# A change to a kernel

A Trainium2 kernel in raw Bass. Each change is traced through the code before it is run; then its result is given, and at the end why.

## The inputs

From the reference program:

~~~python
kernel_name = 'mk_gnn_resnorm_d2_gnn_r8_2a0757'
~~~

The reference program's inputs, by name, type and shape:

~~~text
x: float32 [12500, 128]
src: int32 [200000]
dst: int32 [200000]
edge_attr_128: float32 [200000, 128]
L0_gnn_W_l: float32 [128, 128]
L0_gnn_W_r: float32 [128, 128]
L0_gnn_att: float32 [4, 32]
L0_gnn_bias: float32 [128]
L0_gnn_ln_gamma: float32 [128]
L0_gnn_ln_beta: float32 [128]
L1_gnn_W1: float32 [128, 128]
L1_gnn_b1: float32 [128]
L1_gnn_W2: float32 [128, 128]
L1_gnn_b2: float32 [128]
~~~

## The kernel

This version passes the check below. Parts that the changes do not touch are left out, as marked.

~~~python
from contextlib import ExitStack
import concourse.bass as bass
from concourse import mybir
F32 = mybir.dt.float32
I32 = mybir.dt.int32
ALU = mybir.AluOpType
ACT = mybir.ActivationFunctionType
AX = mybir.AxisListType
P = 128
D = 128
H = 4
C = D // H
T = 8
G = P * T
U = 4
# ... lines 16 to 20 left out
DW = D + H
PITCH = 144
BIG = 2.0 ** 112
GAT_SLOPE, MLP_SLOPE, EPS = 0.2, 0.01, 1e-5
SOFT_LINKS = 5
EXTRA = 0
LAST = 2
# ... lines 28 to 40 stand in the diff
        at = a * (self.c // ring) + b
        return at if self.j is None else self.j * (a * (self.u // ring)) + at
    def at_least(self, n):
        return self.j is not None or self.c >= n
def node_loop(eng, pairs, stages):
    def steps(j, numbers):
        for c in numbers:
            for stage, lag in stages:
                if j is not None or 0 <= c - lag < pairs:
                    stage(Group(j, c - lag, UP))
    steps(None, range(UP))
# ... lines 52 to 74 stand in the diff
            n = max(hi - lo, 0) * width
            while len(pool) < used + n:
                pool.append(eng.alloc_register(f"{tag}_{len(pool)}"))
            regs, used = pool[used:used + n], used + n
            if n:
                eng.load(regs, table[0:1, bass.ds(lo * width if j is None else j * (U * width) + lo * width, n)])
            held.append((lo, width, regs))
        def near(k, g):
# ... lines 83 to 92 stand in the diff
    with eng.While(lambda: eng.snap(n) <= eng.snap(span[1])):
        body()
        eng.reg_add(n, n, 1)
def wait_alone(eng, waits, sem, value):
    eng.wait_ge(sem, value)
    eng.sem_inc(waits, 1)
class Chain:
    def __init__(self, eng, sem):
        self.eng, self.sem, self.base, self.n = eng, sem, 0, 0
    def at(self, base, n=0):
        self.base, self.n = base, n
# ... lines 104 to 106 left out
    def link(self, ins):
        self.mark(ins)
        self.eng.wait_ge(self.sem, self.base + self.n)
def build(nc, a, out, edges, groups, blocks):
    nodes, real = blocks * P, REAL
    pairs = blocks // 2
    assert groups % U == 0 and groups > U and pairs % UP == 0 and pairs > UP
    assert nodes - 2 * UP * P <= real <= nodes - SPAN
    assert edges % T == 0 and 0 < groups * G - edges < G
    ctx = ExitStack()
    with ctx:
        def sb(name, shape, dt=F32):
            return ctx.enter_context(nc.sbuf_tensor(name, shape, dt))
        def pb(name, shape):
            return ctx.enter_context(nc.psum_tensor(name, shape, F32))
        xl_table = nc.dram_tensor("xl_table", (nodes, DW), F32, kind="Internal").ap()
        xr_table = nc.dram_tensor("xr_table", (nodes + P, D), F32, kind="Internal").ap()
# ... lines 124 to 129 stand in the diff
        node_row = sb("node_row", [P, P])
        ids_i = sb("ids_i", [P, blocks], I32)
        node_id = sb("node_id", [P, blocks])
        w_lr = sb("w_lr", [P, 2 * D + H])
        w1, w2 = sb("w1", [P, D]), sb("w2", [P, D])
        att = sb("att", [P, D])
# ... lines 136 to 144 left out
        ends_i = sb("ends_i", [1, 2 * groups], I32)
# ... lines 146 to 148 left out
        spans = sb("spans", [1, 2 * groups], I32)
        starts = sb("starts", [1, groups + EXTRA + 2], I32)
        spots = groups // U + LAST
        homes = sb("homes", [1, spots + 2], I32)
# ... lines 153 to 155 left out
        src_idx = [sb(f"src_idx{s}", [P, T], I32) for s in range(U)]
        dst_near = [sb(f"dst_near{s}", [P, T + 2], I32) for s in range(U)]
        dst_row = [sb(f"dst_row{s}", [P, G + T], I32) for s in range(U)]
        xr_win = [sb(f"xr_win{s}", [P, D]) for s in range(U)]
        xr_more = sb("xr_more", [P, D])
        node_of = [sb(f"node_of{s}", [P, G]) for s in range(2)]
# ... lines 162 to 187 left out
        back = pT1[:, 3 * P:3 * P + 2 * H]
# ... lines 189 to 194 left out
        pool_waits, pe_waits, v_waits, sp_waits, act_waits = (
            nc.alloc_semaphore(n) for n in ("pool_waits", "pe_waits", "v_waits", "sp_waits", "act_waits"))
        sems = {}
        def S(name):
            if name not in sems:
                sems[name] = nc.alloc_semaphore(name)
            return sems[name]
# ... lines 202 to 208 left out
        xl_pair = xl_table.rearrange("(q p b) d -> q p b d", b=2, p=P)
        xl_again = xl_table[:, 0:D].rearrange("(q p b) d -> q p b d", b=2, p=P)
        x1_pair = x1_table.rearrange("(q p b) d -> q p b d", b=2, p=P)
        xr_pairs = xr_table[0:nodes, :].rearrange("(q p b) d -> q p b d", b=2, p=P)
        sums_blocks = sums_table[0:nodes, :].rearrange("(j q p b) k -> j p q b k", q=UP, b=2, p=P)
        def slots(t, width=D):
            flat = t[:, 0:G].bitcast(F32) if t in dst_row else \
                t[:, :, :].rearrange("p t d -> p (t d)") if len(t.shape) == 3 else t[:, :]
            return [flat[:, k:k + 2 * width].rearrange("p (b d) -> p b d", b=2)
                    for k in range(0, G - 2 * width + 1, 2 * width)]
        row_slots = slots(rows[0]) + slots(rows[1]) + slots(rows[2]) + slots(rows[3])
        ring_x, ring_a = row_slots[0:2 * R], row_slots[2 * R:3 * R]
        ring_b = (slots(edge_of[0]) + slots(edge_of[1]))[0:R]
        ring_w = (slots(edge_of[0], DW) + slots(edge_of[1], DW))[0:R]
# ... lines 223 to 232 left out
        with nc.Block() as block:
            @block.sync
            def _(sp):
                for t, n in ((w_lr[:, 0:D], "W_l"), (w_lr[:, DW:DW + D], "W_r")):
                    sp.dma_start(t, a[n]).then_inc(S("products_in"), 16)
                def load(q):
                    if q.at_least(2 * R):
                        sp.wait_ge(S("x_taken"), q.times(1, 1 - 2 * R))
                    s = q.c % (2 * R)
                    sp.dma_start(ring_x[s], x_pair[q.times(1)]).then_inc(S(f"x_in{s}"), 16)
# ... lines 243 to 248 left out
                node_loop(sp, pairs, [(load, 0), (store, 7)])
                for g in range(AHEAD):
                    sp.dma_start(src_idx[g][:, :], bass.AP(a["src"].tensor, g * G, [[T, P], [1, T]]))\
                      .then_inc(S(f"src_in0{g}"), 16)
# ... lines 253 to 256 left out
            def _(pool):
                pool.memset(ident[:, :], 0.0).then_inc(S("ident0"), 1)
                pool.wait_ge(S("ident0"), 1)
                pool.affine_select(out=ident[:, :], in_=ident[:, :], compare_op=ALU.not_equal, fill=1.0,
                                   base=0, pattern=[[-1, P]], channel_multiplier=1).then_inc(S("ident_ready"), 1)
                pool.iota(iota_i[:, :], pattern=[[1, P]], base=0, channel_multiplier=0).then_inc(S("iota_ready"), 1)
                pool.iota(ids_i[:, :], pattern=[[P, blocks]], base=0, channel_multiplier=1)\
                    .then_inc(S("iota_ready"), 1)
                def add_linear(q):
                    pool.wait_ge(S("self_summed"), q.times(1, 1))
                    e_of = e_self_pair[:, q.times(1)]
                    pool.tensor_tensor(e_of, e_of, ring_w[q.c % R][:, :, D:DW], ALU.add).then_inc(S("e_made"), 1)
                node_loop(pool, pairs, [(add_linear, 0)])
            @block.tensor
            def _(pe):
# ... lines 272 to 280 left out
                def product(q):
# ... lines 282 to 288 left out
                    for b in range(2):
                        ins = pe.matmul(lr_bank[q.c % 2][:, b, 0:DW + D], ring_a[q.c % R][:, b, :], w_lr[:, :],
# ... lines 291 to 296 left out
            def _(act):
# ... lines 298 to 302 left out
                ends = a["dst"][1:1 + groups * G].rearrange("(o g e) -> o g e", o=1, e=G)
                end_of = ends_i[:, :].rearrange("o (g k) -> o g k", k=2)
                with nc.allow_non_contiguous_dma(reason="one number of each group"):
                    act.dma_start(end_of[:, :, 0:1], ends[:, :, 0:1]).then_inc(S("ends_in"), 16)
                    act.dma_start(end_of[:, 0:groups - 1, 1:2], ends[:, 0:groups - 1, G - 1:G]).then_inc(S("ends_in"), 16)
# ... lines 308 to 310 left out
                act.dma_start(xr_table[nodes:nodes + P, :], win[:, 0:D]).then_inc(S("pad_out"), 16)
                for first in range(real, nodes, P):
                    n = min(P, nodes - first)
                    act.dma_start(x1_table[first:first + n, :], win[0:n, 0:D]).then_inc(S("pad_out"), 16)
# ... lines 315 to 319 left out
                def copy_out(q):
# ... lines 321 to 325 left out
                    act.activation(ring_w[s], lr_bank[q.c % 2][:, :, 0:DW], ACT.Copy).then_inc(S("xl_ready"), 1)
                    act.activation(xr_pair[:, q.times(1)], lr_bank[q.c % 2][:, :, DW:DW + D], ACT.Copy)\
# ... lines 328 to 335 left out
                act.wait_ge(S("pad_out"), 16 + 16 * -(-(nodes - real) // P))
                act.wait_ge(S("late_in"), 112)
            @block.vector
            def _(v):
# ... lines 340 to 351 left out
                link(v.tensor_reduce(w_lr[:, D:DW], att_part.rearrange("p (h c) -> p h c", h=H), AX.X, ALU.add))
                link(v.tensor_scalar(w_lr[:, D:DW], w_lr[:, D:DW], GAT_SLOPE, None, ALU.mult))
# ... lines 354 to 366 left out
                pair_of = [t[:, :].rearrange("o (g k) -> o g k", k=2) for t in (ends_i, spans)]
                link(v.tensor_copy(spans[:, :], ends_i[:, :]))
# ... lines 369 to 372 left out
                passed, limits, step_on = (prod[:, :, :].rearrange("p t d -> p (t d)")[0:1, k:k + groups + EXTRA] for k in (0, 256, 512))
# ... lines 374 to 378 left out
                v.tensor_scalar(starts[:, 1:groups + EXTRA], passed[:, 0:groups + EXTRA - 1], -float(nodes - P), -1.0,
                                ALU.max, ALU.mult)
                rest = starts[:, groups + EXTRA + 1:groups + EXTRA + 2]
                link(v.tensor_scalar(rest, passed[:, groups + EXTRA - 1:groups + EXTRA], float(real + P - 1), None, ALU.add))
                link(v.tensor_scalar(rest, rest, 7, None, ALU.arith_shift_right))
                link(v.tensor_scalar(starts[:, groups + EXTRA:groups + EXTRA + 1], passed[:, groups + EXTRA - 1:groups + EXTRA],
# ... lines 385 to 391 left out
                v.tensor_scalar(homes[:, 1:spots], passed[:, 0:spots - 1], -float(nodes - SPAN), -1.0, ALU.max, ALU.mult)
# ... lines 393 to 399 left out
                def hidden_self(q):
# ... lines 401 to 403 left out
                    r = lr_bank[q.c % 2][:, :, DW:DW + D]
# ... lines 405 to 415 left out
        end_phase(*[f"src_in0{g}" for g in range(AHEAD)])
        SET = 1864
        room = sums[:, :, :].rearrange("p b k -> p (b k)")
        msets = room[:, 3 * groups * T:3 * groups * T + (1 + LAST) * SET].rearrange("p (f w) -> p f w", w=SET)
        at_x, at_xl, at_sums, at_pair, at_tmp, at_stat = 0, 256, 520, 792, 808, 816
        at_agg, at_self, at_norm, at_out = 840, 1096, 1352, 1608
        def piece(k, at, width=2 * D):
            return msets[:, k, at:at + width]
# ... lines 424 to 426 left out
            return msets[:, k0:k1, at_sums:at_sums + 2 * WC].rearrange("p f (b k) -> p f b k", b=2)
        def pair_of_weights(k0, k1):
            return msets[:, k0:k1, at_pair:at_pair + 4 * H].rearrange("p f (k b) -> p f k b", k=2)
        flat_h = [t[:, :, :].rearrange("p t d -> p (t d)") for t in ph]
        sum_bank = [flat_h[1][:, 0:2 * D], flat_h[1][:, 0:2 * D], flat_h[0][:, 0:2 * D], pT1[:, 0:2 * D]]
        out_of_bank = [flat_h[1][:, 512:512 + 2 * D], flat_h[1][:, 512:512 + 2 * D], flat_h[0][:, 512:512 + 2 * D], pT2[:, 0:2 * D]]
# ... lines 433 to 438 stand in the diff
        def stats_at(k0, k1):
            return msets[:, k0:k1, at_stat:at_stat + 24].rearrange("p f (b s) -> p f b s", b=2)
        def merge_phase(g):
            return 0 if not g.at_least(1) else (g.c - 1) % U + 1
        def merge_of(g):
            return Group(g.j, (g.c - 1) // U, 1)
# ... lines 445 to 447 left out
        def left_over(eng, tag, body, left, size, span=None):
            n, n16 = eng.alloc_register(f"{tag}_n"), eng.alloc_register(f"{tag}_n16")
            if span is None:
                span = [eng.alloc_register(f"{tag}_start"), eng.alloc_register(f"{tag}_count")]
                eng.load(span, left)
            eng.reg_mov(n16, 16)
            def one_window():
                body(span[0], lambda: eng.snap(n, min_val=1, max_val=1 << 20), lambda: eng.snap(n16, min_val=1, max_val=1 << 20))
                eng.reg_add(span[0], span[0], size)
                eng.reg_add(n16, n16, 16)
            further_windows(eng, n, span, one_window)
        def add_up(pe, bank, parts):
            for k, part in enumerate(parts):
                ins = pe.matmul(bank, ident[:, :], part, start=(k == 0), stop=(k == len(parts) - 1))
# ... lines 462 to 504 left out
        def weighted(v, k):
# ... lines 506 to 509 left out
            own = piece(k, at_xl, 2 * DW).rearrange("p (b d) -> p b d", b=2)[:, :, 0:D]
# ... lines 511 to 542 left out
        def load_group(sp, g):
            s = g.c % U
            sp.wait_ge(S("dst_taken0"), g.times(1, 1))
            sp.dma_start(dst_near[s][:, :], bass.AP(a["dst"].tensor, g.times(G), [[T, P], [1, T + 2]]))\
              .then_inc(S(f"near_in0{s}"), 16)
            sp.dma_start(dst_row[s][:, 0:G + 2], bass.AP(a["dst"].tensor, g.times(G), [[0, P], [1, G + 2]]))\
              .then_inc(S(f"row_in0{s}"), 16)
        def load_sources(sp, g):
            s = g.c % U
            sp.wait_ge(S("src_taken0"), g.times(1, 2))
            sp.dma_start(src_idx[s][:, :], bass.AP(a["src"].tensor, g.times(G), [[T, P], [1, T]]))\
              .then_inc(S(f"src_in0{s}"), 16)
        with nc.Block() as block:
            @block.sync
# ... lines 557 to 562 stand in the diff
                def step(g, near):
                    if g.j is None and g.c >= groups:
                        return
                    if merge_phase(g) == 3:
                        m = merge_of(g)
                        sp.load([home], homes[0:1, bass.ds(m.times(1), 1)])
                        wait_alone(sp, sp_waits, S("e_out"), 16)
                        wait_alone(sp, sp_waits, S("m_residual"), m.times(1, 1))
                        load_rows(sp, home, 0, "m_rows_in")
                    s = g.c % U
                    load_group(sp, g)
                    span = near(g)
                    sp.dma_start(xr_win[s][:, :], window(span[0])).then_inc(S(f"xr_in{s}"), 16)
                    sp.reg_mov(base, span[0])
                    def further():
                        sp.reg_add(base, base, P)
                        sp.reg_add(n_more, n_more, 1)
                        wait_alone(sp, sp_waits, S("xr_more_used"), sp.snap(n_more, min_val=1, max_val=1 << 20))
                        sp.dma_start(xr_more[:, :], window(base)).then_inc(S("xr_more_in"), 16)
# ... lines 582 to 588 stand in the diff
                    load_rows(sp, last_homes[k], 1 + k, "last_rows_in")
                for s in range(BACK):
                    sp.wait_ge(S(f"rows_free0{s}"), groups // U + 1)
                    sp.dma_start(src_idx[s][:, :], bass.AP(a["src"].tensor, s * G, [[T, P], [1, T]]))\
# ... lines 593 to 606 stand in the diff
                                                 ("pe_n", "pe_n_hide", "pe_n_in", "pe_n_sum", "pe_n_win"))
                for r in (n_hide, n_in, n_sum, n_win):
                    pe.reg_mov(r, 0)
                count = lambda r: pe.snap(r, min_val=1, max_val=1 << 20)
                pe.sem_inc(S("xr_more_used"), 1)
                pe.sem_inc(S("node_more_used"), 1)
                pe.sem_inc(S("edge_more_used"), 1)
                pe.sem_inc(S("m_residual"), 1)
                def sources(g):
# ... lines 616 to 619 left out
                    for t in range(T):
                        pe.matmul(h[:, t, :], rows[s][:, t, 0:D], ident[:, :], start=(t % 4 == 0), stop=False,
# ... lines 622 to 654 left out
                def sum_up(g, span):
# ... lines 656 to 672 left out
                    if not (g.j is None and g.c + 2 >= groups):
# ... lines 674 to 685 left out
                for _ in range(24):
                    pe.matmul(pA[0][:, 0:P], ident[:, :], ident[:, :], start=True, stop=True)
                pe.matmul(pA[1][:, 256:512], ident[:, :], w_lr[:, 0:256], start=True, stop=True)
                def step(g, near):
                    more = not (g.j is None and g.c >= groups)
                    beyond = not (g.j is None and g.c + 1 >= groups)
                    if not g.at_least(1):
                        turn_pens(g).then_inc(S("first_turned"), 1)
                        sources(g)
                        targets(g, near(g))
                        attend(g)
                    if beyond:
                        sources(g + 1)
                    if more:
                        pe.wait_ge(S("run_ready"), g.times(1, 1))
                        run_h = by_head(run)
                        pe.transpose(pT1[0:H, 0:P], run_h[:, :, T - 1], ident[:, :])
                        pe.transpose(pT1[0:H, P:2 * P], run_h[:, :, 0], ident[:, :]).then_inc(S("ends_across"), 1)
                    if beyond:
                        targets(g + 1, near(g + 1))
                    if more:
                        wait_alone(pe, pe_waits, S("carry_ready"), g.times(1, 1))
                        pe.transpose(back[:, 0:H], carry_f[:, 0:P], ident[0:H, 0:H])
                        pe.transpose(back[:, H:2 * H], carry_b[:, 1:P + 1], ident[0:H, 0:H])\
                          .then_inc(S("carry_back"), 1)
                    if merge_phase(g) == 2:
                        merge_combine(merge_of(g), 0)
                    if g.at_least(1):
                        sum_up(g + -1, near(g + -1))
                    if beyond:
                        attend(g + 1)
                    if not g.at_least(1):
                        turn_pens(g + 1).then_inc(S("first_turned"), 1)
                    if g.at_least(1):
                        pick_last(g + -1)
                    if merge_phase(g) == 3:
                        merge_residual(merge_of(g), 0)
                sweep(pe, groups, step, spans)
            @block.scalar
            def _(act):
                n, n_win, n_out, node = (act.alloc_register(r) for r in ("act_n", "act_n_win", "act_n_out", "act_node"))
                act.reg_mov(n_win, 0)
                act.reg_mov(n_out, 0)
                count = lambda r: act.snap(r, min_val=1, max_val=1 << 20)
                home = act.alloc_register("act_home")
                act.sem_inc(S("x1_out"), 16)
                act.load([home], homes[0:1, 0:1])
# ... lines 733 to 737 left out
                def next_home(m):
                    act.load([home], homes[0:1, bass.ds(m.times(1, 1), 1)])
# ... lines 740 to 745 left out
                def merge_out(m, k, start):
# ... lines 747 to 750 left out
                    act.dma_start(at_rows(x1_table, act, start, D), piece(k, at_out)).then_inc(S("x1_out"), 16)
                zeros = bass.AP(sums_table.tensor, 0, [[WC, P], [P * WC, blocks + 1], [1, WC]])
                act.dma_start(zeros, win[:, :].unsqueeze(1).to_broadcast([P, blocks + 1, WC]))\
                   .then_inc(S("win_out"), 16)
                def relu(g):
                    for half, k in enumerate(range(0, T, 4)):
# ... lines 757 to 763 left out
                def keep(g, span, between):
                    def visit(k):
# ... lines 766 to 770 left out
                        if k == 0 and not (g.j is None and g.c + 2 >= groups):
# ... lines 772 to 775 left out
                        at = act.snap(node, min_val=0, max_val=nodes - 1)
                        act.dma_start(bass.AP(sums_table.tensor, at * WC, [[WC, P], [1, WC]]), win[:, :])\
# ... lines 778 to 794 left out
                def distance(g):
# ... lines 796 to 800 left out
                    ids = dst_row[s][:, 1:1 + G].rearrange("n (p t) -> n p t", t=T)
# ... lines 802 to 807 left out
                def step(g, near):
                    later = not (g.j is None and g.c + 2 >= groups)
                    if not g.at_least(1):
                        for first in (g, g + 1):
                            enlarge(first)
                            distance(first)
                            node_one_hot(first)
                        act.wait_ge(S("first_turned"), 1)
                        take_pens()
                        relu(g)
                    if merge_phase(g) == 1:
                        merge_load(merge_of(g))
                    if merge_phase(g) == 3:
                        merge_scale(merge_of(g), 0)
                    if not (g.j is None and g.c + 1 >= groups):
                        relu(g + 1)
                    if later:
                        distance(g + 2)
                    def exp_now():
                        if not (g.j is None and g.c >= groups):
                            exponentials(g)
                        if merge_phase(g) == 1:
                            merge_exp(merge_of(g), 0, 1)
                        if merge_phase(g) == 2:
                            guess(act, 0, 1, "m_a", merge_of(g).times(1, 1))
                        if merge_phase(g) == 4:
                            guess(act, 0, 1, "m_b", merge_of(g).times(1, 1))
                    if g.at_least(1):
                        keep(g + -1, near(g + -1), exp_now)
                    else:
                        exp_now()
                        act.wait_ge(S("first_turned"), 2)
                        take_pens()
                    if later:
                        node_one_hot(g + 2)
                        enlarge(g + 2)
                    if merge_phase(g) == 4:
                        merge_out(merge_of(g), 0, home)
                        next_home(merge_of(g))
# ... lines 847 to 854 left out
            def _(v):
# ... lines 856 to 860 left out
                for s in range(U):
                    v.sem_inc(S(f"rows_free0{s}"), 1)
# ... lines 863 to 872 left out
                def further_one_hots(g, span):
                    s = g.c % U
                    first, ids = first_node[:, s:s + 1], dst_row[s][:, 1:1 + G].rearrange("n (p t) -> n p t", t=T)
                    def further():
# ... lines 877 to 879 left out
                        v.tensor_scalar(first, first, float(P), None, ALU.add).then_inc(S("more_chain"), 1)
                        v.wait_ge(S("more_chain"), count(n_hide))
                        v.tensor_scalar(in_tiles(node_more), ids, first, None, ALU.is_equal).then_inc(S("node_more_made"), 1)
# ... lines 883 to 906 left out
                def weigh(g):
# ... lines 908 to 910 left out
                    v.tensor_tensor(heads[:, :, :, 0:C], rows[s][:, :, 0:D].rearrange("p t (h c) -> p t h c", h=H),
                                    weights.rearrange("p h t -> p t h").unsqueeze(3).to_broadcast([P, T, H, C]), ALU.mult)\
                     .then_inc(S(f"rows_free0{s}"), 1)
# ... lines 914 to 986 left out
                def clear_neighbours(m):
                    n = (blocks + 1) * P - m.c * clear if m.j is None else clear
                    v.tensor_copy(neigh_t[:, bass.ds(m.times(clear), min(n, clear))], zero[:, :].to_broadcast([P, min(n, clear)]))
                def step(g, near):
                    last = g + -1
                    more = not (g.j is None and g.c >= groups)
                    if not g.at_least(1):
                        prepare(g)
                        first_of(g)
                        first_of(g + 1)
                        further_one_hots(g, near(g))
                    if more:
                        maxima(g)
                    if not (g.j is None and g.c + 1 >= groups):
                        further_one_hots(g + 1, near(g + 1))
                    if g.at_least(1):
                        carry(last)
                    if more:
                        across(g)
                    if not (g.j is None and g.c + 2 >= groups):
                        first_of(g + 2)
                    if g.at_least(1):
                        edge_one_hot(last, near(last))
                    if not (g.j is None and g.c + 1 >= groups):
                        prepare(g + 1)
                    if more:
                        shift(g)
                    phase, m = merge_phase(g), merge_of(g)
                    if phase == 1:
                        merge_in(m, 0, 1)
                    if phase == 2:
                        merge_stats(m, 0, "m_a")
                    if phase == 3:
                        merge_gamma(m, 0)
                        clear_neighbours(m)
                    if phase == 4:
                        merge_stats(m, 0, "m_b")
                    if more:
                        weigh(g)
                    if phase == 1:
                        merge_weigh(m, 0, 1)
                    if phase == 2:
                        merge_root(m, 0, 1, "m_a")
                    if phase == 4:
                        merge_root(m, 0, 1, "m_b")
                sweep(v, groups, step, spans)
# ... lines 1033 to 1037 left out
        end_phase("last_rows_in", "last_sums_in", "x1_out", *[f"src_in1{s}" for s in range(BACK)])
        def of_last(at):
            return msets[:, 1:1 + LAST, at:at + 2 * D]
# ... lines 1041 to 1044 left out
        def row_of(k, at, b):
            return in_two(piece(k, at))[:, b, :]
        with nc.Block() as block:
            @block.tensor
            def _(pe):
# ... lines 1050 to 1056 left out
            def _(act):
                span = [act.alloc_register(f"act0l_{n}") for n in ("start", "count")]
                act.load(span, homes[:, spots:spots + 2])
# ... lines 1060 to 1063 left out
                for f in range(LAST):
                    wait_alone(act, act_waits, S("last_made"), 1 + f)
                    wait_alone(act, act_waits, S("x1_out"), 16 * (spots - LAST + 1 + f))
                    act.dma_start(at_rows(x1_table, act, act_last[f], D), piece(1 + f, at_out)).then_inc(S("x1_out"), 16)
                wait_alone(act, act_waits, S("x1_out"), 16 * spots + 16)
                n64 = act.alloc_register("act_n64")
                act.reg_mov(n64, 64)
                def rest_scales(start, n, n16):
                    load_rows(act, start, 0, "rest_rows_in")
                    load_sums(act, start, 0, "rest_rows_in")
                    wait_alone(act, act_waits, S("rest_rows_in"), act.snap(n64, min_val=64, max_val=1 << 20))
# ... lines 1075 to 1085 left out
                    act.dma_start(at_rows(x1_table, act, start, D), piece(0, at_out)).then_inc(S("rest_out"), 16)
# ... lines 1087 to 1089 left out
            def _(v):
                last = Chain(v, S("last_chain"))
                def inverse_root(tag, after):
# ... lines 1093 to 1098 left out
                    last.link(v.tensor_tensor(st[:, :, :, 11], st[:, :, :, 9], st[:, :, :, 9], ALU.mult))
                    last.link(v.scalar_tensor_tensor(st[:, :, :, 11], st[:, :, :, 11], -0.5, st[:, :, :, 8], ALU.mult, ALU.mult))
                    last.link(v.scalar_tensor_tensor(st[:, :, :, 9], st[:, :, :, 11], 1.5, st[:, :, :, 9], ALU.add, ALU.mult))
                v.wait_ge(S("last_sums_in"), 16 * LAST)
                weights_in(v, 1, 1 + LAST, last.link).then_inc(S("last_exp_in"), 1)
                v.wait_ge(S("last_exp"), 1)
                weights_out(v, 1, 1 + LAST, last.link)
                for k in range(1, LAST):
                    weighted(v, k)
                last.link(weighted(v, LAST))
                last.link(v.tensor_tensor(of_last(at_agg), of_last(at_agg), of_last(at_self), ALU.add))
                last.link(v.tensor_tensor(of_last(at_agg), of_last(at_agg), of_last(at_norm), ALU.add))
# ... lines 1111 to 1114 left out
                last.link(ins)
# ... lines 1116 to 1118 left out
                last.link(ins)
# ... lines 1120 to 1147 left out
        rooms = room
        dst_all = rooms[:, groups * T:2 * groups * T].bitcast(I32).rearrange("p (g t) -> p g t", t=T)
# ... lines 1150 to 1153 left out
        attr = [dst_row[s][:, 0:G].bitcast(F32).rearrange("p (t d) -> p t d", t=T) for s in range(U)]
# ... lines 1155 to 1159 left out
        out_slot = [relu_h[0][:, t, :] for t in range(2)]
        windows = groups + EXTRA
        left = starts[:, windows:windows + 2]
        def in_range(g, n):
            return g.j is not None or 0 <= g.c < n
        with nc.Block() as block:
# ... lines 1166 to 1171 stand in the diff
                def load(g, parts=P):
                    s = g.c % U
                    sp.wait_ge(S("neigh_summed"), g.times(1, 1))
                    if g.at_least(BACK):
                        sp.dma_start(src_idx[s][:, :], bass.AP(a["src"].tensor, g.times(G), [[T, P], [1, T]]))\
                          .then_inc(S(f"src_in1{s}"), 16)
                    src = bass.AP(a["edge_attr"].tensor, g.times(G * D), [[T * D, parts], [1, T * D]])
                    sp.dma_start(attr[s][0:parts].rearrange("p t d -> p (t d)"), src).then_inc(S(f"attr_in{s}"), 16)
                def load_window(k, start):
                    wait_alone(sp, sp_waits, S("x1_used"), k.times(1, 1))
                    sp.dma_start(x1_slot[k.c % U], rows_of(start)).then_inc(S(f"x1_in{k.c % U}"), 16)
                def step(g, near):
                    if in_range(g, groups):
# ... lines 1185 to 1204 stand in the diff
                pe.reg_mov(n_sum, 0)
                pe.sem_inc(S("neigh_summed"), U)
                def visit(bank, s, one_hot):
                    for k, m in enumerate((attr[s], rows[s][:, :, 0:D])):
                        for t in range(T):
                            ins = pe.matmul(bank, m[:, t, :], one_hot[:, t, :], start=(k == 0 and t == 0),
# ... lines 1211 to 1214 left out
                def sum_group(g, span):
                    s = g.c % U
                    def further():
                        pe.reg_add(n_sum, n_sum, 1)
                        pe.wait_ge(S("again_made"), pe.snap(n_sum, min_val=1, max_val=1 << 20))
# ... lines 1220 to 1225 left out
                    visit(banks[s], s, edge_buf[s]).then_inc(S("neigh_summed"), 1)
# ... lines 1227 to 1243 left out
                def step(g, near):
                    for stage, lag in ((across, 0), (up, 1), (down, 2)):
                        if in_range(g + -lag, windows):
                            stage(g + -lag)
                    if in_range(g, groups):
                        sum_group(g, near(0, g))
                walk(pe, "pe1", groups, step, BACK, EXTRA, [(spans, 2, 0, groups)])
# ... lines 1251 to 1259 left out
            def _(act):
                act.sem_inc(S("normed"), 1)
                act.sem_inc(S("rows_out"), 32)
                def out_rows(start):
                    at = act.snap(start, min_val=0, max_val=nodes - P)
                    return bass.AP(out.tensor, at * D, [[D, P], [1, D]])
# ... lines 1266 to 1286 left out
                def step(g, near):
                    if in_range(g, windows):
                        add_b1(g)
                    if in_range(g + -1, windows):
                        finish(g + -1, near(0, g + -1)[0])
                walk(act, "act1", groups, step, 1, EXTRA, [(starts, 1, 1, windows)])
                wait_alone(act, act_waits, S("rows_out"), 16 * windows + 32)
# ... lines 1294 to 1308 left out
            def _(v):
                n, at, n_sum = (v.alloc_register(r) for r in ("v1_n", "v1_at", "v1_n_sum"))
                v.reg_mov(n_sum, 0)
                count = lambda: v.snap(n_sum, min_val=1, max_val=1 << 20)
# ... lines 1313 to 1320 left out
                def nodes_from(first):
                    return neigh_t[:, bass.ds(v.snap(first, min_val=0, max_val=nodes - 1), P)]
# ... lines 1323 to 1325 left out
                def rel_of(g):
                    return rel_all[:, bass.ds(g.times(1), 1), :].rearrange("p g t -> p (g t)")
                def mark(g):
                    v.wait_ge(S("neigh_summed"), g.times(1, 1))
                    one_hot(edge_buf[g.c % U], rel_of(g)).then_inc(S("edge_made"), 1)
                def mark_further(g, span):
                    def further():
                        v.reg_add(n_sum, n_sum, 1)
                        v.reg_add(at, at, P)
# ... lines 1335 to 1338 left out
                        v.tensor_tensor(nodes_from(at), nodes_from(at), more_bank, ALU.add).then_inc(S("more_added"), 1)
# ... lines 1340 to 1342 left out
                    v.reg_mov(at, span[0])
                    further_windows(v, n, span, further)
                def add(g, span):
                    v.wait_ge(S("neigh_summed"), g.times(1, U + 1))
# ... lines 1347 to 1373 left out
                def step(g, near):
                    if in_range(g, groups):
                        mark(g)
                    if in_range(g + -2, windows):
                        leaky(g + -2)
                    if in_range(g + -3, windows):
                        stats(g + -3)
                        invert(g + -3)
                    if in_range(g + -LAG, groups):
                        add(g + -LAG, near(1, g + -LAG))
                    if in_range(g + -1, windows):
                        h_in(g + -1, near(2, g + -1)[0])
                    if in_range(g, groups):
                        mark_further(g, near(0, g))
                walk(v, "v1", groups, step, BACK, EXTRA, [(spans, 2, 0, groups), (spans, 2, LAG, groups), (starts, 1, 1, windows)])
# ... lines 1389 to 1404 left out
def kernel(**inputs):
# ... lines 1406 to 1409 left out
    src, dst = np.asarray(inputs["src"]), np.asarray(inputs["dst"])
    n, edges = x.shape[0], src.shape[0]
    blocks = -(-(n + 1) // (2 * UP * P)) * 2 * UP
    groups = -(-edges // (U * G)) * U
# ... lines 1414 to 1422 left out
    for name, of in (("W_l", "L0_gnn_W_l"), ("W_r", "L0_gnn_W_r"), ("bias", "L0_gnn_bias"), ("gamma", "L0_gnn_ln_gamma"),
                     ("beta", "L0_gnn_ln_beta"), ("W1", "L1_gnn_W1"), ("b1", "L1_gnn_b1"), ("W2", "L1_gnn_W2"),
                     ("b2", "L1_gnn_b2")):
# ... lines 1426 to 1433 left out
~~~

## The check

Each version is built for the chip and then run in the instruction-level simulator with its race detector on. The run must end, and the outputs must be finite and agree with the reference within bounds. A version can fail by a data race, a semaphore race, a deadlock, NaN or inf, wrong values, a read of memory that it has not written, or a refusal by the build. The simulator fills memory that was never written with NaN and refuses most reads of bytes that still belong to an earlier tile.

## Change 1, to the kernel above

~~~diff
--- before.py
+++ after.py
@@ -28,13 +28,15 @@
 REAL = 12500
 SPAN = 2 * P
 LAG = 1
+FETCH = 8
+BY_SP = ((132, 0, 8), (184, 5, 8))
 BACK = 3
 AHEAD = 1
 class Group:
-    def __init__(self, j, c, u=U):
-        self.j, self.c, self.u = j, c, u
+    def __init__(self, j, c, u=U, part=None):
+        self.j, self.c, self.u, self.part = j, c, u, part
     def __add__(self, n):
-        return Group(self.j, self.c + n, self.u)
+        return Group(self.j, self.c + n, self.u, self.part)
     def times(self, a, b=0):
         return a * self.c + b if self.j is None else self.j * (self.u * a) + (a * self.c + b)
     def use(self, a, b, ring=U):
@@ -52,23 +54,30 @@
     with eng.Fori(0, pairs // UP - 1) as j:
         steps(j, range(UP, 2 * UP))
     steps(None, range(pairs, pairs + max(lag for _, lag in stages)))
-def sweep(eng, groups, step, ends=None, layer=0, back=1):
-    def part(tag, j, first, steps, lo, n):
-        regs = []
-        if ends is not None:
-            regs = [eng.alloc_register(f"ends{layer}_{tag}_{k}") for k in range(2 * n)]
-            eng.load(regs, ends[0:1, bass.ds(2 * first if j is None else j * (2 * U), 2 * n)])
+def turns(eng, lo, hi, stops, turn):
+    for part, stop in enumerate(sorted(stops)):
+        with eng.Fori(lo, stop) as j:
+            turn(j, part)
+        lo = stop
+    with eng.Fori(lo, hi) as j:
+        turn(j, len(stops))
+def sweep(eng, groups, step, ends=None, layer=0, back=1, stops=()):
+    pool = []
+    def part(j, first, steps, lo, n, turn_part=None):
+        while len(pool) < 2 * n:
+            pool.append(eng.alloc_register(f"ends{layer}_{len(pool)}"))
+        regs = pool[0:2 * n]
+        eng.load(regs, ends[0:1, bass.ds(2 * first if j is None else j * (2 * U), 2 * n)])
         for c in steps:
-            step(Group(j, c), lambda g: (regs[2 * (g.c - lo)], regs[2 * (g.c - lo) + 1]))
-    part("head", None, 0, range(back), 0, max(2, back))
-    with eng.Fori(0, groups // U - 1) as j:
-        part("body", j, 0, range(back, U + back), 0, U + max(2, back))
+            step(Group(j, c, part=turn_part), lambda g: (regs[2 * (g.c - lo)], regs[2 * (g.c - lo) + 1]))
+    part(None, 0, range(back), 0, max(2, back))
+    turns(eng, 0, groups // U - 1, stops, lambda j, k: part(j, 0, range(back, U + back), 0, U + max(2, back), k))
     base = groups - U
-    part("tail", None, base, range(base + back, groups + back), base, U)
-def walk(eng, tag, groups, step, back, extra=0, wants=()):
+    part(None, base, range(base + back, groups + back), base, U)
+def walk(eng, tag, groups, step, back, extra=0, wants=(), stops=()):
     loops = (groups - back) // U
     pool = []
-    def part(j, steps, last):
+    def part(j, steps, last, turn_part=None):
         held, used = [], 0
         for table, width, lag, limit in wants:
             lo, hi = max(steps[0] - lag, 0), min(last - lag, limit)
@@ -83,10 +92,9 @@
             lo, width, regs = held[k]
             return regs[(g.c - lo) * width:(g.c - lo + 1) * width]
         for c in steps:
-            step(Group(j, c), near)
+            step(Group(j, c, part=turn_part), near)
     part(None, range(back), back)
-    with eng.Fori(0, loops) as j:
-        part(j, range(back, back + U), back + U)
+    turns(eng, 0, loops, stops, lambda j, k: part(j, range(back, back + U), back + U, k))
     part(None, range(back + U * loops, groups + extra + back), groups + extra + back)
 def further_windows(eng, n, span, body):
     eng.reg_mov(n, 1)
@@ -124,6 +132,11 @@
         sums_table = nc.dram_tensor("sums_table", (nodes + P, WC), F32, kind="Internal").ap()
         e_table = nc.dram_tensor("e_table", (nodes, H), F32, kind="Internal").ap()
         x1_table = nc.dram_tensor("x1_table", (nodes, D), F32, kind="Internal").ap()
+        turns_by_sp = (groups - U) // U * U
+        fetched = FETCH * turns_by_sp
+        staged_rows = sum(P * (hi - lo) for _, lo, hi in BY_SP)
+        assert staged_rows <= fetched <= groups * T
+        stage = [nc.dram_tensor(f"stage{k}", (fetched, w), F32, kind="Internal").ap() for k, w in ((0, DW), (1, D))]
         rows = [sb(f"rows{s}", [P, T, PITCH]) for s in range(U)]
         ident = sb("ident", [P, P])
         iota_i = sb("iota_i", [P, P], I32)
@@ -433,6 +446,37 @@
         def at_rows(table, eng, start, width):
             at = eng.snap(start, min_val=0, max_val=nodes - SPAN)
             return bass.AP(table.tensor, at * width, [[2 * width, P], [1, 2 * width]])
+        fetch_idx = room[0:1, 0:fetched].bitcast(I32)
+        stops = [32, 45]
+        fetches = [FETCH * U * (hi - lo) for lo, hi in zip([0] + stops, stops + [turns_by_sp // U])]
+        tiles_of_sp = {g: (lo, hi) for g, lo, hi in BY_SP}
+        def load_fetch_idx(sp):
+            at = 0
+            for g, lo, hi in BY_SP:
+                n = P * (hi - lo)
+                sp.dma_start(fetch_idx[:, at:at + n].rearrange("o (p t) -> o p t", t=hi - lo),
+                             bass.AP(a["src"].tensor, g * G + lo, [[G, 1], [T, P], [1, hi - lo]])).then_inc(S("fetch_idx_in"), 16)
+                at += n
+            sp.dma_start(fetch_idx[:, at:fetched], bass.AP(a["src"].tensor, 0, [[G, 1], [1, fetched - at]]))\
+              .then_inc(S("fetch_idx_in"), 16)
+        def fetch_rows(sp, regs, table, layer, width, g, back, part):
+            at = FETCH * back
+            sp.load(regs, fetch_idx[0:1, bass.ds(g.times(FETCH, -at), FETCH)])
+            for i in range(FETCH):
+                row = sp.snap(regs[i], min_val=0, max_val=nodes - 1)
+                sp.dma_start(bass.AP(stage[layer].tensor, g.times(FETCH * width, (i - at) * width), [[width, 1], [1, width]]),
+                             bass.AP(table.tensor, row * width, [[width, 1], [1, width]])).then_inc(S(f"staged{layer}{part}{i % 4}"), 16)
+        def bring_staged(pool, layer, width, g):
+            s, (lo, hi), at = g % U, tiles_of_sp[g], 0
+            for part, (other, first, last) in enumerate(BY_SP):
+                if other == g:
+                    break
+                at += P * (last - first)
+            n = hi - lo
+            for i in range(4):
+                pool.wait_ge(S(f"staged{layer}{part}{i}"), 16 * fetches[part] // 4)
+            pool.dma_start(rows[s][:, lo:hi, 0:width], bass.AP(stage[layer].tensor, at * width, [[n * width, P], [width, n], [1, width]]))\
+                .then_inc(S(f"gathered{layer}{s}"), 16 * n)
         def load_rows(eng, start, k, landed):
             for at, table, width in ((at_x, a["x"], D), (at_xl, xl_table, DW), (at_pair + 2 * H, e_table, H)):
                 eng.dma_start(piece(k, at, 2 * width), at_rows(table, eng, start, width)).then_inc(S(landed), 16)
@@ -557,6 +601,8 @@
             def _(sp):
                 base, n, n_more, home = (sp.alloc_register(r) for r in ("sp_base", "sp_n", "sp_n_more", "sp_home"))
                 sp.reg_mov(n_more, 0)
+                fetch_regs = [sp.alloc_register(f"sp_fetch{i}") for i in range(FETCH)]
+                load_fetch_idx(sp)
                 def window(first):
                     rows_at = sp.snap(first, min_val=0, max_val=nodes - 1)
                     return bass.AP(xr_table.tensor, rows_at * D, [[D, P], [1, D]])
@@ -582,7 +628,10 @@
                     further_windows(sp, n, span, further)
                     if not (g.j is None and g.c + AHEAD >= groups):
                         load_sources(sp, g + AHEAD)
-                sweep(sp, groups, step, spans)
+                    if g.part is not None:
+                        sp.wait_ge(S("fetch_idx_in"), 16 * (len(BY_SP) + 1))
+                        fetch_rows(sp, fetch_regs, xl_table, 0, DW, g, 1, g.part)
+                sweep(sp, groups, step, spans, stops=stops)
                 last_homes = [sp.alloc_register(f"sp_home{k}") for k in range(LAST)]
                 sp.load(last_homes, homes[0:1, spots - LAST:spots])
                 for k in range(LAST):
@@ -593,14 +642,26 @@
                       .then_inc(S(f"src_in1{s}"), 16)
             @block.gpsimd
             def _(pool):
-                with pool.Fori(0, groups // U) as j:
+                def turn(j, skip=None):
                     for s in range(U):
-                        wait_alone(pool, pool_waits, S(f"src_in0{s}"), j * 16 + 16)
+                        lo, hi = tiles_of_sp[skip] if skip is not None and skip % U == s else (T, T)
+                        if (lo, hi) != (0, T):
+                            wait_alone(pool, pool_waits, S(f"src_in0{s}"), j * 16 + 16)
                         wait_alone(pool, pool_waits, S(f"rows_free0{s}"), j + 1)
-                        for t in range(T):
+                        for t in [t for t in range(T) if not lo <= t < hi]:
                             pool.indirect_dma_start(rows[s][:, t, 0:DW], None, xl_table[:, :],
                                                     bass.IndirectOffsetOnAxis(ap=src_idx[s][:, t:t + 1], axis=0))\
                                 .then_inc(S(f"gathered0{s}"), 16)
+                        if hi > lo:
+                            bring_staged(pool, 0, DW, skip)
+                first = 0
+                for skip in tiles_of_sp:
+                    with pool.Fori(first, skip // U) as j:
+                        turn(j)
+                    turn(skip // U, skip)
+                    first = skip // U + 1
+                with pool.Fori(first, groups // U) as j:
+                    turn(j)
             @block.tensor
             def _(pe):
                 n, n_hide, n_in, n_sum, n_win = (pe.alloc_register(r) for r in
@@ -1166,6 +1227,7 @@
             @block.sync
             def _(sp):
                 sp.dma_start(dst_all, bass.AP(a["dst"].tensor, 1, [[T, P], [G, groups], [1, T]])).then_inc(S("dsts_in"), 16)
+                fetch_regs = [sp.alloc_register(f"sp1_fetch{i}") for i in range(FETCH)]
                 def rows_of(start):
                     at = sp.snap(start, min_val=0, max_val=nodes - P)
                     return bass.AP(x1_table.tensor, at * D, [[D, P], [1, D]])
@@ -1185,20 +1247,35 @@
                         load(g, P if g.j is not None else min(P, -(-(edges - g.c * G) // T)))
                     if in_range(g + -2, windows):
                         load_window(g + -2, near(0, g + -2)[0])
-                walk(sp, "sp1", groups, step, BACK, EXTRA, [(starts, 1, 2, windows)])
+                    if g.part is not None:
+                        fetch_rows(sp, fetch_regs, x1_table, 1, D, g, BACK, g.part)
+                walk(sp, "sp1", groups, step, BACK, EXTRA, [(starts, 1, 2, windows)], stops)
                 def load_left(start, n, n16):
                     wait_alone(sp, sp_waits, S("left_done"), n())
                     sp.dma_start(x1_slot[0], rows_of(start)).then_inc(S("left_in"), 16)
                 left_over(sp, "sp1l", load_left, left, P)
             @block.gpsimd
             def _(pool):
-                with pool.Fori(0, groups // U) as j:
+                def turn(j, skip=None):
                     for s in range(U):
-                        wait_alone(pool, pool_waits, S(f"src_in1{s}"), j * 16 + 16)
-                        for t in range(T):
+                        lo, hi = tiles_of_sp[skip] if skip is not None and skip % U == s else (T, T)
+                        if (lo, hi) != (0, T):
+                            wait_alone(pool, pool_waits, S(f"src_in1{s}"), j * 16 + 16)
+                        for t in [t for t in range(T) if not lo <= t < hi]:
                             pool.indirect_dma_start(rows[s][:, t, 0:D], None, x1_table[:, :],
                                                     bass.IndirectOffsetOnAxis(ap=src_idx[s][:, t:t + 1], axis=0))\
                                 .then_inc(S(f"gathered1{s}"), 16)
+                        if hi > lo:
+                            pool.wait_ge(S("neigh_summed"), skip + 1)
+                            bring_staged(pool, 1, D, skip)
+                first = 0
+                for skip in tiles_of_sp:
+                    with pool.Fori(first, skip // U) as j:
+                        turn(j)
+                    turn(skip // U, skip)
+                    first = skip // U + 1
+                with pool.Fori(first, groups // U) as j:
+                    turn(j)
             @block.tensor
             def _(pe):
                 n, n_sum = pe.alloc_register("pe1_n"), pe.alloc_register("pe1_n_sum")
~~~

### Trace

1. Hunks in order.
 - Constants and `Group`: adds `FETCH`, `BY_SP` and a `part` field carried by `__add__`.
 - `turns`, `sweep`, `walk`: loops split at `stops`; end registers pooled.
 - DRAM: `stage0` (width 132) and `stage1` (width 128).
 - Helpers: `fetch_idx` in `room`, semaphores `fetch_idx_in` and `staged{layer}{part}{i%4}`, `bring_staged` into `rows[s]`.
 - Layer 0 sync: index load and eight row copies per step.
 - Layer 0 gpsimd: groups 132 and 184 special; the `src_in0` wait is conditional.
 - Layer 1 sync and gpsimd: the same with `src_in1`, plus a `neigh_summed` wait.

2. Sizes. `BY_SP` needs groups above 184, and `turns(..., hi=groups // U - 1)` with stop 45 must not run backwards. The edge count is 200000, from the input list. With groups = 196 as a working value: `turns_by_sp` = 192, `fetched` = 1536, `staged_rows` = 1024 + 384 = 1408, and groups*T = 1568. The assert holds. There are 48 trips, split 32, 13 and 3; `fetches` = 1024, 416 and 96, which sum to 1536.

3. Does `fetch_rows` cover the right rows? Layer 0 has back 1: `g.times(8, -8)` is 32j + 8c - 8 with c = 1..4. Trip 0 gives 0, 8, 16, 24; trip 31 ends on rows 1016..1023; trip 47 ends at 1535. Layer 1 has back 3: 32j + 8c - 24 with c = 3..6, the same range, and `walk` has (196 - 3)//4 = 48 loops. The row offset is (8g + i - at)*width, matching the index. Part 0 finishes 1024 rows, all of group 132; part 1 reaches row 1439, beyond 1408. Coverage is right.

4. Semaphore totals. Each step puts two copies on each of four semaphores. Part 0 has 128 steps: 256 copies, 4096. The wait is 16 * 1024 // 4 = 4096. Part 1: 52 steps, 104 copies, 1664, equal to 16 * 416 // 4. These are full totals, so an intermediate count cannot satisfy them. Part 2 is never read.

5. Layout. The index DMA puts src[g*G + lo + 8p + t] at at + p*n + t. `bring_staged` reads `[[n * width, P], [width, n], [1, width]]` from at*width into `rows[s][:, lo:hi, 0:width]`, so partition p and tile lo + t get the right row. Group 184 has at = 1024, n = 3, five normal gathers and 48 counts: 80 + 48 = 128. Group 132 gets 16*8 = 128. The Trainium skill's DMA page allows a larger multiple of 16, with the excess added by Pool; only a full count means landed. PE's wait in `sources` is in left-out lines ahead of the tile loop.

6. Is `fetch_idx` intact? It is partition 0, columns 0..1535 of `room`; `msets` starts at 3*groups*T and `dst_all` at groups*T = 1568. What else layer 1 places in the first region (lines 1150-1153) is left out. Layer 0 waits `fetch_idx_in` for 48, three DMAs. No printed line overwrites it.

7. Could Pool wait for SP for ever? Layer 0 part 0 ends at step 31*4 + 4 = 128, whose own last load is for group 129; this does not need group 132. Part 1 ends at step 180, before 184. Layer 1: part 0 ends at step 130, which waits `neigh_summed` >= 131, group 126 summed; part 1 ends at 182. No cycle is seen in printed waits.

8. Slot reuse of `rows`. Layer 0 still waits `rows_free0`: turn 33 wants 34, one initial plus groups 0..128 step 4, which are 33 weighings. In layer 1 the explicit `pool.wait_ge(S("neigh_summed"), skip + 1)` wants 133 = U + 129, so group 128 is summed. The reuse of the rows is closed by those lines.

9. Removed waits: `if (lo, hi) != (0, T): wait_alone(... src_in0 ...)`. For group 132 (lo, hi) = (0, 8), so no wait occurs at turn 33. SP nevertheless still runs `load_sources(sp, g + AHEAD)` at step 131, writing `src_idx[0]` for group 132. At step 135 it writes `src_idx[0]` again for group 136. What orders the first write before the second?

10. Formerly Pool's wait for `src_in0{0}` >= 33*16 + 16 = 544 observed that load, the gathers followed, and consumption of those gathers led round to SP. Now group 132 comes from `stage0`, and its gathered count says nothing about the `src_idx[0]` load. SP's guard is `src_taken0` >= 138; the increment line is left out, but no printed line waits the skipped `src_in0{0}` value before turn 34. Turn 34 wants 560, which needs the second load to have landed already, so it comes too late to order them.

11. Does the shared SP queue order the two writes? The Trainium skill's DMA page says that two DMAs through the same engine and queue are not ordered as to writing; the completion semaphore is the ordering available. There is a physical mitigation: increments are strongly ordered per SDMA engine, and the later 16-engine `dst_near` load's increments land after earlier writes on each engine. That makes corruption unlikely, but it is not a wait on the first load's semaphore. The existing `wait_alone(act, act_waits, S("x1_out"), ...)` before successive writes from one queue shows explicit ordering for overlapping writes.

12. Layer 1 repeats it. `load(132)` writes `src_idx[0]` under `src_in1{0}`; `load(136)` waits `neigh_summed` >= 137, group 132 summed. That sum needs the staged rows and `attr_in`, not `src_in1{0}` for group 132. Group 184 keeps its wait in both layers, so only group 132 is exposed.

13. Does it become a semaphore fault? At turn 34 the total 560 needs both loads complete, and the next load to the slot follows consumption. The wait has one meaning. Values are also safe in group 132, which never reads `src_idx`; group 136 could read stale indices only if the older write landed last.

14. Weighing. Deadlock, layout, totals and `rows` reuse close on printed lines. The open fault is two DMA writes to `src_idx[0]`, groups 132 and 136, with the only observing wait removed. A detector that follows completion semaphores should report a write-write data race in layer 0 first. The remaining doubt is whether left-out lines, or the detector's treatment of one queue, supply the order. The forecast is a data race.

Verdict before the run: it fails with a data race (chance of passing: 41 in 100).

### Result

The version failed with a semaphore race.

~~~text
SemaphoreRace: Pool (I-6726) clears semaphore 137:staged020 from 384 to 0 but is not ordered after these increments of it, which may then land after it:
  SP (I-2673) (incremented it to 16)
  SP (I-2717) (incremented it to 32)
  SP (I-2813) (incremented it to 48)
  SP (I-2857) (incremented it to 64)
  SP (I-2981) (incremented it to 80)
  SP (I-3025) (incremented it to 96)
  SP (I-3119) (incremented it to 112)
  SP (I-3163) (incremented it to 128)
~~~

## Trying a fix

Pool clears `staged020` (layer 0, part 2, lane 0) from 384 with its increments unordered. SP listings stop at 128, after eight; 384 means 24 copies. `fetch_rows` puts two copies per step on each lane, so part 2 ran 12 steps: three trips after stop 45, agreeing with step 2's working 196 groups. `turns` numbers that closing loop `len(stops)`, and `if g.part is not None:` fetches there too. `bring_staged` waits only for parts 0 and 1, one per `BY_SP` entry, so no printed wait observes part 2. Step 4 noted this without drawing the consequence. A repair must observe those copies before the clear or not issue them. Parts 0 and 1 already cover 1440 rows against 1408 needed, so omitting them loses nothing. Layer 1 makes the same slip with `staged12`.

~~~diff
--- before.py
+++ after.py
@@ -629,5 +629,5 @@
                     if not (g.j is None and g.c + AHEAD >= groups):
                         load_sources(sp, g + AHEAD)
-                    if g.part is not None:
+                    if g.part is not None and g.part < len(BY_SP):
                         sp.wait_ge(S("fetch_idx_in"), 16 * (len(BY_SP) + 1))
                         fetch_rows(sp, fetch_regs, xl_table, 0, DW, g, 1, g.part)
@@ -1248,5 +1248,5 @@
                     if in_range(g + -2, windows):
                         load_window(g + -2, near(0, g + -2)[0])
-                    if g.part is not None:
+                    if g.part is not None and g.part < len(BY_SP):
                         fetch_rows(sp, fetch_regs, x1_table, 1, D, g, BACK, g.part)
                 walk(sp, "sp1", groups, step, BACK, EXTRA, [(starts, 1, 2, windows)], stops)
~~~

No part 2 semaphore is created in either layer, and Pool's full-total waits for parts 0 and 1 stay at 4096 and 1664. Rows 0 to 1407 are still staged. What may still show is layer 1, where left-out lines might place something over `fetch_idx`, or the `src_idx[0]` writes of steps 9 to 12. The report at the clear after layer 0 names no such write, which weighs for a pass. Chance of passing: 73 in 100.

The patched version passed the check.

The run confirms that issuing no part 2 copies clears the report; the patched version was not run on a chip. It is a cure: the uncounted increments are gone. The two hunks were tested only together. Given up are the part 2 copies, which nothing read. The forecast's "the clear after layer 0" rests in part on left-out lines, those of the body of `end_phase`, though its call after layer 0 is printed.

## Why change 1 failed

The deciding rule is the message's own: a clear must be ordered after every earlier increment of the semaphore. The code that emits the clear is not printed. Before the change these semaphores did not exist, and the printed gathers' `src_in` loads were counted by Pool.

Harm on a chip is unclear. The DMA page says the semaphore must be 0 at first DMA use, so a late increment could spoil a later use.

The trace in hindsight. Step 4 held the fact and passed it by: "Part 2 is never read." It asked whether intermediate counts could satisfy a wait, and not what orders increments that no wait counts. Setting `staged{layer}{part}{i % 4}` for part 2 against the waits in `bring_staged` would have shown eight such semaphores over the two layers. The closing `act.wait_ge(S("pad_out"), ...)` shows the kernel counting completions at the end of a phase. Step 13 looked for a semaphore fault only on `src_in0`, and step 14 counted the totals as closed, which they were not for part 2.

Step 14, on the ground of steps 9 to 12, forecast a data race on `src_idx[0]`, and neither run reported one. The patched version does not restore the `src_in0` or `src_in1` wait for group 132, and it passed, so the checker accepted the skip. That pass settles nothing about a chip. Step 11 called strongly ordered increments a mere mitigation. The DMA page says such an increment lands only after every earlier write of that engine, so a full wait on a later 16-engine load does order the earlier write. The consumer's wait on such a load, and what leads from it to SP's load for group 136, rest on left-out lines.

To carry over. When a change adds semaphores, as here one set for each numbered part of a split loop, find for each what orders all its increments before its clear, for example a full-count wait. The increments of a leftover part that no consumer uses must be ordered too, or not issued.
